# A change to a kernel

A Trainium2 kernel in Tile for eight cores. Each change is traced through the code before it is run; then its result is given, and at the end why.

## The inputs

From the reference program:

~~~python
kernel_name = 'mk_seq_preln_d1_jaxref_r8_f2696e'
_drawn_inputs = setup_float32
def setup_float32(seed: int=0):
    np.random.seed(seed)
    _w = jnp.asarray
    def _L0_attn_setup():
        import jax, jax.numpy as jnp
        import numpy as np
        NUM_HEADS = 16
        HIDDEN = 128
        HEAD = HIDDEN // NUM_HEADS
        key = jax.random.key(0)
        k1, k2 = jax.random.split(key)
        embeddings = jax.random.normal(k1, (4, 256, HIDDEN), dtype=jnp.float32)
        w_qkv = jax.random.normal(k2, (HIDDEN, 3 * HIDDEN), dtype=jnp.float32) * (1.0 / np.sqrt(HIDDEN))
        return {'embeddings': embeddings, 'w_qkv': w_qkv}
    _L0_attn_in = _L0_attn_setup()
    def _L0_ffn_setup():
        import jax, jax.numpy as jnp
        import numpy as np
        EPS = 1e-09
        key = jax.random.key(0)
        k1, k2, k3, k4 = jax.random.split(key, 4)
        B, T, H, D, E = (2, 256, 128, 128, 8)
        x = jax.random.normal(k1, (B, T, H), dtype=jnp.float32)
        gate_w = jax.random.normal(k2, (E, H), dtype=jnp.float32) * 0.02
        gate_up_proj = jax.random.normal(k3, (E, H, 2 * D), dtype=jnp.float32) * 0.02
        down_proj = jax.random.normal(k4, (E, D, H), dtype=jnp.float32) * 0.02
        return {'x': x, 'gate_w': gate_w, 'gate_up_proj': gate_up_proj, 'down_proj': down_proj}
    _L0_ffn_in = _L0_ffn_setup()
    _d = {'L0_attn_embeddings': _L0_attn_in['embeddings'], 'L0_attn_w_qkv': _L0_attn_in['w_qkv'], 'L0_ffn_gate_w': _L0_ffn_in['gate_w'], 'L0_ffn_gate_up_proj': _L0_ffn_in['gate_up_proj'], 'L0_ffn_down_proj': _L0_ffn_in['down_proj']}
    _x0 = _d['L0_attn_embeddings']
    _d['L0_attn_embeddings'] = jax.random.normal(jax.random.fold_in(jax.random.key(0), 1), (16, 512, 128), dtype=_x0.dtype)
    del _x0
    return _d
def setup_float32(seed=0):
    import zlib
    import numpy as np
    out = dict(_drawn_inputs(seed))
    spreads = {}
    factors = {'L0_ffn_gate_w': 8.0, 'L0_ffn_gate_up_proj': 8.0, 'L0_ffn_down_proj': 8.0}
    for name, (base, spread) in spreads.items():
        noise = np.random.default_rng([zlib.crc32(name.encode()), seed]).standard_normal(out[name].shape)
        drawn = base * np.exp(spread * noise) if base else spread * noise
        out[name] = jnp.asarray(drawn.astype(out[name].dtype))
    for name, factor in factors.items():
        out[name] = (out[name] * factor).astype(out[name].dtype)
    return out
def setup_inputs():
    return {k: jnp.asarray(v).astype(jnp.bfloat16) for k, v in setup_float32(0).items()}
~~~

## The kernel

This version passes the check below.

~~~python
import math
import concourse.bass as bass
from concourse import mybir
from concourse.masks import make_identity
F32 = mybir.dt.float32
BF16 = mybir.dt.bfloat16
ACT = mybir.ActivationFunctionType
ALU = mybir.AluOpType
AX = mybir.AxisListType
ENG = mybir.EngineType
NCORE = 8
H = 16
D = 8
HID = 128
NE = 8
SCALE = 1.0 / math.sqrt(128.0)
GROUPS = [list(range(8))]
BLOCKS = [(0, 0, 2), (0, 2, 2), (1, 0, 2), (1, 2, 2)]
def input_shard_spec():
    return {"L0_attn_embeddings": (("core_a", "core_b", "hbm"), None, None)}
def kernel(tc, ins, outs):
    nc = tc.nc
    x_d = ins["L0_attn_embeddings"]
    w_d = ins["L0_attn_w_qkv"]
    gw_d = ins["L0_ffn_gate_w"]
    gu_d = ins["L0_ffn_gate_up_proj"]
    dp_d = ins["L0_ffn_down_proj"]
    out_d = outs[0]
    PSUM = bass.MemoryType.PSUM
    DRAM = bass.MemoryType.DRAM
    with (
        tc.tile_pool(name="const", bufs=1) as cp,
        tc.tile_pool(name="work", bufs=2) as wp,
        tc.tile_pool(name="pt", bufs=5) as pp,
        tc.tile_pool(name="dr", bufs=2, space=DRAM) as drp,
        tc.tile_pool(name="ps_s", bufs=2, space=PSUM) as ps_s,
        tc.tile_pool(name="ps_f", bufs=1, space=PSUM) as ps_f,
        tc.tile_pool(name="ps_o", bufs=1, space=PSUM) as ps_o,
        tc.tile_pool(name="ps_m", bufs=1, space=PSUM) as ps_m,
    ):
        x_sb = cp.tile([128, 2, 4, HID], BF16, name="x_sb")
        xr = x_d.rearrange("b (p t) h -> p b t h", t=4)
        nc.sync.dma_start(out=x_sb[:, 0], in_=xr[:, 0])
        w_sb = cp.tile([128, 384], BF16, name="w_sb")
        nc.scalar.dma_start(out=w_sb[:], in_=w_d[:, :])
        nc.sync.dma_start(out=x_sb[:, 1], in_=xr[:, 1])
        gw_sb = cp.tile([NE, HID], BF16, name="gw_sb")
        nc.sync.dma_start(out=gw_sb[:], in_=gw_d[:, :])
        gu_sb = cp.tile([128, NE, 256], BF16, name="gu_sb")
        nc.sync.dma_start(out=gu_sb[:], in_=gu_d.rearrange("e h q -> h e q"))
        dp_sb = cp.tile([128, NE, HID], BF16, name="dp_sb")
        nc.sync.dma_start(out=dp_sb[:], in_=dp_d.rearrange("e q h -> q e h"))
        epsb = cp.tile([128, 1], F32, name="epsb")
        nc.vector.memset(epsb[:], 1e-5)
        idb = cp.tile([128, 128], BF16, name="idb")
        idf = cp.tile([128, 128], F32, name="idf")
        mask = cp.tile([128, H], F32, name="mask")
        nhalf = cp.tile([128, 8], F32, name="nhalf")
        vaug = cp.tile([128, 2, 4, H, 9], BF16, name="vaug")
        make_identity(nc, idb[:])
        nc.gpsimd.memset(mask[:], 1.0)
        nc.gpsimd.affine_select(
            out=mask[:], in_=mask[:], compare_op=ALU.is_ge, fill=0.0, base=0,
            pattern=[[-8, H]], channel_multiplier=1,
        )
        nc.gpsimd.affine_select(
            out=mask[:], in_=mask[:], compare_op=ALU.is_ge, fill=0.0, base=7,
            pattern=[[8, H]], channel_multiplier=-1,
        )
        nc.gpsimd.memset(nhalf[:], -0.5)
        nc.gpsimd.memset(vaug[:], 1.0)
        make_identity(nc, idf[:])
        kT = [cp.tile([128, 512], BF16, name=f"kT{b}") for b in range(2)]
        qT = [cp.tile([128, 512], BF16, name=f"qT{b}") for b in range(2)]
        qm = [[cp.tile([128, 512], BF16, name=f"qm{b}_{h}") for h in range(H)] for b in range(2)]
        xnT = [cp.tile([128, 512], BF16, name=f"xnT{b}") for b in range(2)]
        gwT = cp.tile([128, NE], F32, name="gwT")
        def ln_stats(src, nt):
            st = wp.tile([128, nt, 6], F32, name=f"st{nt}")
            mv = wp.tile([128, nt, 2], F32, name=f"mv{nt}")
            for t in range(nt):
                nc.vector.bn_stats(st[:, t, :], src[:, t, :])
            for t in range(nt):
                nc.vector.bn_aggr(mv[:, t, :], st[:, t, :])
            return mv
        def ln_rstd_pool(mv, nt):
            rs = wp.tile([128, nt], F32, name=f"rs{nt}")
            nc.gpsimd.tensor_scalar(rs[:], mv[:, :, 1], 1e-5, None, op0=ALU.add)
            nc.gpsimd.tensor_tensor(out=rs[:], in0=rs[:], in1=nhalf[:, :nt], op=ALU.pow)
            return rs
        def ln_rstd_act(mv, nt):
            rs = wp.tile([128, nt], F32, name=f"rs{nt}")
            nc.scalar.activation(rs[:], mv[:, :, 1], ACT.Sqrt, bias=epsb[:])
            nc.vector.reciprocal(rs[:], rs[:])
            return rs
        def ln_apply(xn, src, mv, rs, t):
            nc.vector.tensor_scalar(
                xn, src, mv[:, t, 0:1], rs[:, t : t + 1], op0=ALU.subtract, op1=ALU.mult
            )
        def stage_a(b):
            S = {}
            def stats():
                S["mv"] = ln_stats(x_sb[:, b], 4)
                S["rs"] = ln_rstd_act(S["mv"], 4) if b == 0 else ln_rstd_pool(S["mv"], 4)
                S["xn"] = wp.tile([128, 4, HID], BF16, name="xn")
            def trans():
                for t in range(4):
                    ln_apply(S["xn"][:, t, :], x_sb[:, b, t, :], S["mv"], S["rs"], t)
                tp = ps_m.tile([128, 512], BF16, name="tp", tag="m")
                for t in range(4):
                    nc.tensor.transpose(tp[:, t * 128 : (t + 1) * 128], S["xn"][:, t, :], idb[:])
                nc.vector.tensor_copy(xnT[b][:], tp[:])
            def qk():
                kp = ps_f.tile([128, 512], F32, name="kp", tag="f")
                nc.tensor.matmul(kp[:], w_sb[:, 128:256], xnT[b][:], start=True, stop=True)
                qp = ps_m.tile([128, 512], F32, name="qp", tag="m")
                nc.tensor.matmul(qp[:], w_sb[:, 0:128], xnT[b][:], start=True, stop=True)
                if b == 0:
                    nc.scalar.copy(kT[b][:], kp[:])
                else:
                    nc.vector.tensor_copy(kT[b][:], kp[:])
                nc.vector.tensor_copy(qT[b][:], qp[:])
            def v():
                vp = ps_f.tile([128, 4, H, D], F32, name="vp", tag="f")
                for t in range(4):
                    nc.tensor.matmul(
                        vp[:, t], xnT[b][:, t * 128 : (t + 1) * 128], w_sb[:, 256:384],
                        start=True, stop=True,
                    )
                nc.vector.tensor_copy(vaug[:, b, :, :, 0:8], vp[:])
            return stats, trans, qk, v
        def make_mask(b, h, eng):
            eng.tensor_scalar(
                qm[b][h][:], qT[b][:], mask[:, h : h + 1], 1.0, op0=ALU.mult, op1=ALU.mult
            )
        def attn_slot(blk, i, o_ps):
            b, t0, nt = BLOCKS[blk]
            q0, nq = t0 * 128, nt * 128
            nh = 2 // nt
            heads = [i * nh + j for j in range(nh)]
            s_ps = ps_s.tile([128, nh, 4, nq], F32, name=f"s_ps{nt}", tag="s")
            for j, h in enumerate(heads):
                for kc in range(4):
                    nc.tensor.matmul(
                        s_ps[:, j, kc], kT[b][:, kc * 128 : (kc + 1) * 128],
                        qm[b][h][:, q0 : q0 + nq], start=True, stop=True,
                    )
            p = pp.tile([128, nh, 4, nq], BF16, name=f"p{nt}", tag="p")
            nc.scalar.activation(p[:], s_ps[:], ACT.Exp, scale=SCALE)
            def pv():
                for j, h in enumerate(heads):
                    for qt in range(nt):
                        for kc in range(4):
                            nc.tensor.matmul(
                                o_ps[:, qt, h, :], p[:, j, kc, qt * 128 : (qt + 1) * 128],
                                vaug[:, b, kc, h, :],
                                start=(h == 0 and qt == 0 and kc == 0), stop=(kc == 3),
                                skip_group_check=True,
                            )
            return pv
        class Post:
            def __init__(self, blk, o_ps, last):
                self.b, self.t0, self.nt = BLOCKS[blk]
                self.o_ps, self.last = o_ps, last
                self.tok = self.nt * 128
                self.ne = 4 // self.nt
                self.gu, self.tbs = {}, {}
            def norm(self):
                nt, o_ps = self.nt, self.o_ps
                rec = wp.tile([128, nt, H], F32, name=f"rec{nt}")
                nc.vector.reciprocal(rec[:], o_ps[:, :, :, 8])
                ctx = wp.tile([128, nt, H, D], F32, name=f"ctx{nt}")
                nc.vector.tensor_tensor(
                    out=ctx[:], in0=o_ps[:, :, :, 0:8],
                    in1=rec[:].unsqueeze(3).to_broadcast([128, nt, H, D]), op=ALU.mult,
                )
                self.x1 = wp.tile([128, nt, HID], F32, name=f"x1{nt}", bufs=3)
                nc.vector.tensor_tensor(
                    out=self.x1[:], in0=ctx[:].rearrange("p t h d -> p t (h d)"),
                    in1=x_sb[:, self.b, self.t0 : self.t0 + nt, :], op=ALU.add,
                )
                self.mv = ln_stats(self.x1, nt)
                self.rs = ln_rstd_pool(self.mv, nt)
            def ln2(self):
                nt = self.nt
                h2 = wp.tile([128, nt, HID], F32, name=f"h2{nt}")
                for t in range(nt):
                    ln_apply(h2[:, t, :], self.x1[:, t, :], self.mv, self.rs, t)
                hp = ps_m.tile([128, nt * 128], F32, name=f"hp{nt}", tag="m")
                for t in range(nt):
                    nc.tensor.transpose(hp[:, t * 128 : (t + 1) * 128], h2[:, t, :], idf[:])
                self.h2T32 = wp.tile([128, nt * 128], F32, name=f"h2T32{nt}")
                nc.vector.tensor_copy(self.h2T32[:], hp[:])
                self.h2T = wp.tile([128, nt * 128], BF16, name=f"h2T{nt}")
                nc.vector.tensor_copy(self.h2T[:], self.h2T32[:])
            def logits(self):
                nt = self.nt
                bc = [128, nt, NE]
                lg = ps_m.tile([128, nt, NE], F32, name=f"lg{nt}", tag="m")
                for t in range(nt):
                    nc.tensor.matmul(
                        lg[:, t, :], self.h2T32[:, t * 128 : (t + 1) * 128], gwT[:],
                        start=True, stop=True,
                    )
                mx = wp.tile([128, nt], F32, name=f"mx{nt}")
                nc.vector.tensor_reduce(out=mx[:], in_=lg[:], op=ALU.max, axis=AX.X)
                self.sh = sh = wp.tile(bc, F32, name=f"sh{nt}")
                nc.vector.tensor_tensor(
                    out=sh[:], in0=lg[:], in1=mx[:].unsqueeze(2).to_broadcast(bc), op=ALU.subtract
                )
            def route(self):
                nt = self.nt
                bc = [128, nt, NE]
                pe = wp.tile(bc, F32, name=f"pe{nt}")
                nc.scalar.activation(pe[:], self.sh[:], ACT.Exp)
                sm = wp.tile([128, nt], F32, name=f"sm{nt}")
                nc.vector.tensor_reduce(out=sm[:], in_=pe[:], op=ALU.add, axis=AX.X)
                nc.vector.reciprocal(sm[:], sm[:])
                pn = wp.tile(bc, F32, name=f"pn{nt}")
                nc.vector.tensor_tensor(
                    out=pn[:], in0=pe[:], in1=sm[:].unsqueeze(2).to_broadcast(bc), op=ALU.mult
                )
                top = wp.tile([128, nt, 8], F32, name=f"top{nt}")
                for t in range(nt):
                    nc.vector.max(out=top[:, t, :], in_=pn[:, t, :])
                s2 = wp.tile([128, nt], F32, name=f"s2{nt}")
                nc.vector.scalar_tensor_tensor(
                    out=s2[:], in0=top[:, :, 0], scalar=1e-9, in1=top[:, :, 1],
                    op0=ALU.add, op1=ALU.add,
                )
                nc.vector.reciprocal(s2[:], s2[:])
                nc.vector.memset(top[:, :, 2:8], -1.0)
                rem = wp.tile(bc, F32, name=f"rem{nt}")
                for t in range(nt):
                    nc.vector.match_replace(
                        out=rem[:, t, :], in_to_replace=top[:, t, :],
                        in_values=pn[:, t, :], imm_value=0.0,
                    )
                sel = wp.tile(bc, F32, name=f"sel{nt}")
                nc.vector.tensor_tensor(out=sel[:], in0=pn[:], in1=rem[:], op=ALU.subtract)
                nc.vector.tensor_tensor(
                    out=sel[:], in0=sel[:], in1=s2[:].unsqueeze(2).to_broadcast(bc), op=ALU.mult
                )
                s3 = wp.tile([128, nt], F32, name=f"s3{nt}")
                nc.vector.tensor_reduce(out=s3[:], in_=sel[:], op=ALU.add, axis=AX.X)
                nc.vector.tensor_scalar(s3[:], s3[:], 1e-9, None, op0=ALU.add)
                nc.vector.reciprocal(s3[:], s3[:])
                self.r = wp.tile([128, NE, nt], BF16, name=f"r{nt}")
                nc.vector.scalar_tensor_tensor(
                    out=self.r[:].rearrange("p e t -> p t e"), in0=sel[:], scalar=0.5,
                    in1=s3[:].unsqueeze(2).to_broadcast(bc),
                    op0=ALU.mult, op1=ALU.mult,
                )
                self.c = wp.tile([128, NE, self.tok], BF16, name=f"c{nt}")
            def rbc_dma(self):
                nt = self.nt
                rt = ps_m.tile([NE * nt, 128], BF16, name=f"rt{nt}", tag="m")
                nc.tensor.transpose(rt[:], self.r[:].rearrange("p e t -> p (e t)"), idb[:])
                rts = wp.tile([NE * nt, 128], BF16, name=f"rts{nt}")
                nc.vector.tensor_copy(rts[:], rt[:])
                rd = drp.tile([NE * nt, 128], BF16, name=f"rd{nt}")
                nc.sync.dma_start(out=rd[:], in_=rts[:])
                self.rb = wp.tile([128, NE, self.tok], BF16, name=f"rb{nt}")
                nc.sync.dma_start(
                    out=self.rb[:].rearrange("p e q -> p (e q)"),
                    in_=rd[:].rearrange("a q -> (a q)").unsqueeze(0).to_broadcast([128, NE * self.tok]),
                )
            def rbc_pe(self):
                nt = self.nt
                self.rb = []
                for i in range(2 if nt == 1 else 4):
                    pool, tag = (ps_s, "s")
                    rb = pool.tile([128, self.ne, self.tok], F32, name=f"rbp{nt}", tag=tag)
                    for j in range(self.ne):
                        for t in range(nt):
                            e = i * self.ne + j
                            nc.tensor.matmul(
                                rb[:, j, t * 128 : (t + 1) * 128],
                                self.r[:, e, t : t + 1].to_broadcast([128, 128]), idb[:],
                                start=True, stop=True,
                            )
                    self.rb.append(rb)
            def gu_mm(self, i, w, tail=False):
                ne, tok = self.ne, self.tok
                if w == 0:
                    if tail:
                        gu = ps_s.tile([128, 2, ne, tok], F32, name=f"gut{self.nt}", tag="s")
                    else:
                        gu = ps_f.tile([128, 2, ne, tok], F32, name=f"gu{self.nt}", tag="f")
                    self.gu[i] = gu
                for j in range(ne):
                    nc.tensor.matmul(
                        self.gu[i][:, w, j], gu_sb[:, i * ne + j, w * 128 : (w + 1) * 128],
                        self.h2T[:], start=True, stop=True,
                    )
            def glu(self, i):
                ne, tok, gu = self.ne, self.tok, self.gu[i]
                th = wp.tile([128, ne, tok], BF16, name="th", tag="th")
                nc.scalar.activation(th[:], gu[:, 0], ACT.Tanh, scale=0.5)
                ta = wp.tile([128, ne, tok], BF16, name="ta", tag="ta")
                nc.vector.scalar_tensor_tensor(
                    out=ta[:], in0=th[:], scalar=1.0, in1=gu[:, 0], op0=ALU.add, op1=ALU.mult
                )
                tb = wp.tile([128, ne, tok], BF16, name="tb", tag="tb", bufs=6)
                nc.vector.tensor_tensor(out=tb[:], in0=ta[:], in1=gu[:, 1], op=ALU.mult)
                self.tbs[i] = tb
            def group(self, i, tail=False):
                self.gu_mm(i, 0, tail)
                self.gu_mm(i, 1, tail)
                self.glu(i)
            def scale(self, i, eng):
                sl = slice(i * self.ne, (i + 1) * self.ne)
                rb = self.rb[i][:] if isinstance(self.rb, list) else self.rb[:, sl, :]
                eng.tensor_tensor(out=self.c[:, sl, :], in0=self.tbs[i][:], in1=rb, op=ALU.mult)
            def down(self):
                for t in range(self.nt):
                    self.down_mm(t)
                self.emit()
            def down_mm(self, t):
                nt = self.nt
                if t == 0:
                    self.dn = ps_m.tile([128, nt, HID], F32, name=f"dn{nt}", tag="m")
                dn = self.dn
                if True:
                    for e in range(NE):
                        nc.tensor.matmul(
                            dn[:, t, :], self.c[:, e, t * 128 : (t + 1) * 128], dp_sb[:, e, :],
                            start=(e == 0), stop=(e == NE - 1),
                        )
            def emit(self):
                nt, dn = self.nt, self.dn
                ob = wp.tile([128, nt * HID], BF16, name=f"ob{nt}")
                nc.vector.tensor_tensor(
                    out=ob[:], in0=self.x1[:].rearrange("p t h -> p (t h)"),
                    in1=dn[:].rearrange("p t h -> p (t h)"), op=ALU.add,
                )
                every = wp.tile([128, NCORE, nt * HID], BF16, name=f"every{nt}")
                with tc.collective(replica_groups=GROUPS, shared_outs=[every[:]], sems=1) as cc:
                    (recv,) = cc.sems
                    inc = cc.remote_dma_broadcast_einops(
                        every[:], ob[:], remote_sem=recv, repeat="R p f -> S p R f"
                    )
                    cc.wait_inc(recv, inc, acquire=[every[:]])
                ov = out_d.rearrange("(r b) (p t) h -> b p r t h", b=2, t=4)
                nc.sync.dma_start(
                    out=ov[self.b, :, :, self.t0 : self.t0 + nt, :],
                    in_=every[:].rearrange("p r (t h) -> p r t h", h=HID),
                )
        a0 = stage_a(0)
        a1 = stage_a(1)
        slots = [(blk, i) for blk in range(len(BLOCKS)) for i in range(8 * BLOCKS[blk][2])]
        pending = []
        sched = {}
        def at(s, f):
            sched.setdefault(s, []).append(f)
        with tc.manual_schedule(engines={ENG.PE, ENG.Activation}):
            for f in a0[:3]:
                f()
            for h in range(3):
                make_mask(0, h, nc.vector)
            for s, (blk, i) in enumerate(slots):
                nt = BLOCKS[blk][2]
                if i == 0:
                    o_ps = ps_o.tile([128, nt, H, 9], F32, name=f"o_ps{nt}", tag="o")
                pv = attn_slot(blk, i, o_ps)
                if s == 0:
                    a0[3]()
                if s < 13:
                    make_mask(0, s + 3, nc.vector)
                if s == 2:
                    gwp = ps_m.tile([128, NE], BF16, name="gwp", tag="m")
                    nc.tensor.transpose(gwp[:], gw_sb[:], idb[0:NE, 0:NE])
                    nc.vector.tensor_copy(gwT[:], gwp[:])
                if s in (3, 5, 7, 9):
                    a1[(s - 3) // 2]()
                if 12 <= s < 28:
                    make_mask(1, s - 12, nc.gpsimd)
                if len(pending) == 2:
                    pending.pop(0)()
                pending.append(pv)
                for f in sched.pop(s, []):
                    f()
                if i == 8 * nt - 1 and blk < len(BLOCKS) - 1:
                    P = Post(blk, o_ps, False)
                    at(s + 2, P.norm)
                    at(s + 6, P.ln2)
                    at(s + 8, P.logits)
                    at(s + 10, P.route)
                    at(s + 14, P.rbc_dma)
                    for g in range(4 if nt == 2 else 2):
                        at(s + 9 + 3 * g, lambda P=P, g=g: P.gu_mm(g, 0))
                        at(s + 10 + 3 * g, lambda P=P, g=g: P.gu_mm(g, 1))
                        at(s + 11 + 3 * g, lambda P=P, g=g: P.glu(g))
                        at(s + 20 + g, lambda P=P, g=g: P.scale(g, nc.gpsimd))
                    for t in range(nt):
                        at(s + 25 + t, lambda P=P, t=t: P.down_mm(t))
                    at(s + 25 + nt, P.emit)
            for pv in pending:
                pv()
            for s in sorted(sched):
                for f in sched[s]:
                    f()
            P = Post(len(BLOCKS) - 1, o_ps, True)
            P.norm()
            P.ln2()
            P.logits()
            P.group(0, tail=True)
            P.group(1, tail=True)
            P.route()
            if P.nt == 2:
                P.group(2)
                P.group(3, tail=True)
            P.rbc_pe()
            for g in range(4 if P.nt == 2 else 2):
                P.scale(g, nc.vector)
            P.down()
~~~

## The check

Each version is built for the chip and then run in the instruction-level simulator with its race detector on. The run must end, and the outputs must be finite and agree with the reference within bounds. A version can fail by a data race, a semaphore race, a deadlock, NaN or inf, wrong values, a read of memory that it has not written, or a refusal by the build. The simulator fills memory that was never written with NaN and refuses most reads of bytes that still belong to an earlier tile. Tile gives a tile its slot at its first write; tiles of one tag take their slots in the order in which the code first writes them, while other ready work may be reordered; a deadlock over slots is found when the kernel is built.

## Change 1, to the kernel above

~~~diff
--- before.py
+++ after.py
@@ -34,7 +34,7 @@
         tc.tile_pool(name="pt", bufs=5) as pp,
         tc.tile_pool(name="dr", bufs=2, space=DRAM) as drp,
         tc.tile_pool(name="ps_s", bufs=2, space=PSUM) as ps_s,
-        tc.tile_pool(name="ps_f", bufs=1, space=PSUM) as ps_f,
+        tc.tile_pool(name="ps_f", bufs=2, space=PSUM) as ps_f,
         tc.tile_pool(name="ps_o", bufs=1, space=PSUM) as ps_o,
         tc.tile_pool(name="ps_m", bufs=1, space=PSUM) as ps_m,
     ):
@@ -163,7 +163,7 @@
                 self.b, self.t0, self.nt = BLOCKS[blk]
                 self.o_ps, self.last = o_ps, last
                 self.tok = self.nt * 128
-                self.ne = 4 // self.nt
+                self.ne = 2 // self.nt
                 self.gu, self.tbs = {}, {}
             def norm(self):
                 nt, o_ps = self.nt, self.o_ps
@@ -266,27 +266,24 @@
                     in_=rd[:].rearrange("a q -> (a q)").unsqueeze(0).to_broadcast([128, NE * self.tok]),
                 )
             def rbc_pe(self):
-                nt = self.nt
+                nt, n = self.nt, 2 * self.ne
                 self.rb = []
-                for i in range(2 if nt == 1 else 4):
-                    pool, tag = (ps_s, "s")
-                    rb = pool.tile([128, self.ne, self.tok], F32, name=f"rbp{nt}", tag=tag)
-                    for j in range(self.ne):
+                per = 4 // self.nt
+                for i in range(NE // per):
+                    rb = ps_s.tile([128, per, self.tok], F32, name=f"rbp{nt}", tag="s")
+                    for e in range(per):
                         for t in range(nt):
-                            e = i * self.ne + j
                             nc.tensor.matmul(
-                                rb[:, j, t * 128 : (t + 1) * 128],
-                                self.r[:, e, t : t + 1].to_broadcast([128, 128]), idb[:],
+                                rb[:, e, t * 128 : (t + 1) * 128],
+                                self.r[:, i * per + e, t : t + 1].to_broadcast([128, 128]), idb[:],
                                 start=True, stop=True,
                             )
-                    self.rb.append(rb)
-            def gu_mm(self, i, w, tail=False):
+                    self.rb += [rb[:, k * n : (k + 1) * n, :] for k in range(per // n)]
+            def gu_mm(self, i, w, gu=None):
                 ne, tok = self.ne, self.tok
                 if w == 0:
-                    if tail:
-                        gu = ps_s.tile([128, 2, ne, tok], F32, name=f"gut{self.nt}", tag="s")
-                    else:
-                        gu = ps_f.tile([128, 2, ne, tok], F32, name=f"gu{self.nt}", tag="f")
+                    if gu is None:
+                        gu = ps_f.tile([128, 2, ne, tok], F32, name=f"gu{self.nt}", tag="f")[:]
                     self.gu[i] = gu
                 for j in range(ne):
                     nc.tensor.matmul(
@@ -301,17 +298,23 @@
                 nc.vector.scalar_tensor_tensor(
                     out=ta[:], in0=th[:], scalar=1.0, in1=gu[:, 0], op0=ALU.add, op1=ALU.mult
                 )
-                tb = wp.tile([128, ne, tok], BF16, name="tb", tag="tb", bufs=6)
-                nc.vector.tensor_tensor(out=tb[:], in0=ta[:], in1=gu[:, 1], op=ALU.mult)
-                self.tbs[i] = tb
-            def group(self, i, tail=False):
-                self.gu_mm(i, 0, tail)
-                self.gu_mm(i, 1, tail)
+                if i % 2 == 0:
+                    self.tbs[i // 2] = wp.tile([128, 2, ne, tok], BF16, name="tb", tag="tb", bufs=6)
+                nc.vector.tensor_tensor(
+                    out=self.tbs[i // 2][:, i % 2], in0=ta[:], in1=gu[:, 1], op=ALU.mult
+                )
+            def group(self, i, gu=None):
+                self.gu_mm(i, 0, gu)
+                self.gu_mm(i, 1, gu)
                 self.glu(i)
             def scale(self, i, eng):
-                sl = slice(i * self.ne, (i + 1) * self.ne)
-                rb = self.rb[i][:] if isinstance(self.rb, list) else self.rb[:, sl, :]
-                eng.tensor_tensor(out=self.c[:, sl, :], in0=self.tbs[i][:], in1=rb, op=ALU.mult)
+                n = 2 * self.ne
+                sl = slice(i * n, (i + 1) * n)
+                rb = self.rb[i] if isinstance(self.rb, list) else self.rb[:, sl, :]
+                eng.tensor_tensor(
+                    out=self.c[:, sl, :], in0=self.tbs[i][:].rearrange("p a e q -> p (a e) q"),
+                    in1=rb, op=ALU.mult,
+                )
             def down(self):
                 for t in range(self.nt):
                     self.down_mm(t)
@@ -387,14 +390,17 @@
                     at(s + 8, P.logits)
                     at(s + 10, P.route)
                     at(s + 14, P.rbc_dma)
-                    for g in range(4 if nt == 2 else 2):
-                        at(s + 9 + 3 * g, lambda P=P, g=g: P.gu_mm(g, 0))
-                        at(s + 10 + 3 * g, lambda P=P, g=g: P.gu_mm(g, 1))
-                        at(s + 11 + 3 * g, lambda P=P, g=g: P.glu(g))
-                        at(s + 20 + g, lambda P=P, g=g: P.scale(g, nc.gpsimd))
+                    nu = 4 * nt
+                    for g in range(nu):
+                        k = s + 8 + (3 * g + 1) // 2
+                        at(k, lambda P=P, g=g: P.gu_mm(g, 0))
+                        at(k, lambda P=P, g=g: P.gu_mm(g, 1))
+                        at(k + 1, lambda P=P, g=g: P.glu(g))
+                    for g in range(nu // 2):
+                        at(max(s + 20, s + 8 + 3 * g + 4), lambda P=P, g=g: P.scale(g, nc.gpsimd))
                     for t in range(nt):
-                        at(s + 25 + t, lambda P=P, t=t: P.down_mm(t))
-                    at(s + 25 + nt, P.emit)
+                        at(s + 26 + t, lambda P=P, t=t: P.down_mm(t))
+                    at(s + 26 + nt, P.emit)
             for pv in pending:
                 pv()
             for s in sorted(sched):
@@ -404,13 +410,12 @@
             P.norm()
             P.ln2()
             P.logits()
-            P.group(0, tail=True)
-            P.group(1, tail=True)
+            for g in range(2 * P.nt):
+                P.group(g)
             P.route()
-            if P.nt == 2:
-                P.group(2)
-                P.group(3, tail=True)
+            for g in range(2 * P.nt, 4 * P.nt):
+                P.group(g)
             P.rbc_pe()
-            for g in range(4 if P.nt == 2 else 2):
+            for g in range(2 * P.nt):
                 P.scale(g, nc.vector)
             P.down()
~~~

### Trace

1. The hunks in order.
- Pools: `ps_f` goes from bufs=1 to bufs=2, tag "f".
- `Post.__init__`: `self.ne = 2 // self.nt`. With every block at nt=2, ne goes from 2 to 1.
- `rbc_pe`: per = 4 // 2 = 2, n = 2, four tiles of tag "s", and `self.rb` becomes a list of APs.
- `gu_mm`: `tail` becomes `gu=None`; the tile [128,2,1,256] F32 is taken from "f" as `[:]`.
- `glu`: `tb` becomes [128,2,1,256], shared by an even and an odd i.
- `scale`: indices run over pairs, and the input is rearranged.
- Schedule: eight gu units, new slot numbers, `down_mm` at s+26 and emit at s+28.
- Tail: eight groups, all in "f"; `scale` runs over four.

2. PSUM space, with 8 banks of 2 KiB per partition. `s_ps`: nh = 2//2 = 1, so [128,1,4,256] F32 is 4096 B, 2 banks, and two slots take 4. Tag "f": `kp` is 512 F32 = 2048 B, `vp` is 4·16·8 = 512 F32 = 2048 B, and `gu2` is now 2·1·256·4 = 2048 B. Before the change `gu2` was 2·2·256·4 = 4096 B, 2 banks in one slot. Two slots of 1 bank are 2 again. `o_ps` is 2·16·9·4 = 1152 B, 1 bank. Tag "m" is at most 2048 B (`qp`), 1 bank. Total 4+2+1+1 = 8, exactly the 8 banks the Trainium skill's PSUM page gives. It fits.

3. Does a matmul cross a bank or spoil an accumulation? In `gu_mm`, `self.gu[i][:, w, j]` with j=0 is 256 F32 at byte 0 (w=0) or 1024 (w=1), within one bank. Both have start=True and stop=True. The second start clears the bank's written bits, not its data, and the first product is already complete with no later addition. Nothing accumulates onto it, so the values stand. In `rbc_pe`, a [128,2,256] F32 tile is 2048 B with four single-shot products of 128 columns each; the same reasoning closes it.

4. Indices in `rbc_pe`: i runs 0..3, e runs 0..1, and the expert is `i * per + e`. i=0 gives 0,1; i=2 gives 4,5; i=3 gives 6,7. per // n = 2 // 2 = 1, so each tile adds `rb[:, 0:2, :]`, and `self.rb` has 4 entries. `scale(i)` uses sl = 2i..2i+2 and `self.rb[i]`: experts match. `isinstance(self.rb, list)` holds after `+=` on a list. In the DMA route `self.rb` is a tile and `self.rb[:, sl, :]` is [128,2,256].

5. Indices in `gu_mm`: expert `i * ne + j` = i, i in 0..7. `gu_sb[:, 7, 128:256]` is in range. `self.tbs[i // 2][:, i % 2]` is [128,1,256], and `ta`, `gu[:, 1]` are [128,1,256]. Pair k holds experts 2k and 2k+1. The rearrange "p a e q -> p (a e) q" with e=1 gives [128,2,256], merging strides 256 and 256. `self.c[:, sl, :]` agrees. Pair 3 has c[:,6:8]; all eight experts of `c` are written before `down_mm`.

6. Does an AP `gu` work where a tile stood? `self.gu[i][:, w, j]` on [128,2,1,256] gives [128,256]; `gu[:, 0]` gives [128,1,256]. Indexing an AP is ordinary slicing. VectorE reads `gu` from PSUM: the first op has in0=`th` in SBUF, in1=`gu[:,0]` in PSUM; the second has `ta` in SBUF and `gu[:,1]` in PSUM. That is one PSUM input each, as the PSUM page allows. In tail `scale`, tb is SBUF and rb PSUM on `nc.vector`. In the mid blocks `scale` runs on gpsimd with tb, rb and c all in SBUF. Legal.

7. The schedule for the first Post. slots: 4 blocks × 16; s = 15, 31, 47. k = s+8+(3g+1)//2: g=0 → s+8, 1 → s+10, 2 → s+11, 3 → s+13, 4 → s+14, 5 → s+16, 6 → s+17, 7 → s+19. glu falls at k+1, the last at s+20. Is `h2T` written before gu_mm at s+8? ln2 is at s+6. Is each `self.gu[i]` written before its glu? Yes, one step earlier. At s+11 g=1's glu (registered before g=2's matmuls) runs first; at s+14, g=3's glu precedes g=4's matmuls. At s+8 logits is registered before g=0; both need only h2T.

8. Slots of "f": g=2's first write needs g=0's release. g=0's glu is at s+9, before s+11. g=3 at s+13 needs g=1, whose glu is at s+11. g=7 at s+19 needs g=5, glu at s+17. Under manual PE and Activation order, no writer precedes its predecessor's reader. The first unit of block 0 comes at 23; a1's `kp` and `vp` (slots 5..9) are written and copied earlier.

9. Scale times: max(s+20, s+12+3g): g=0 → s+20, 1 → s+20, 2 → s+20, 3 → s+21. Pair 3 needs glu 7, at s+20. At s+20, glu 7 is registered before the scales anyway. rbc_dma at s+14 follows route at s+10, which allocates `c`. `down_mm` at s+26, s+27 follows s+21; emit is at s+28. The first block's emit is at 43.

10. Lifetimes across Posts: the next Post has norm at s'+2 = s+18, ln2 at s+22, logits s+24, route s+26. Tag "m" has one slot: `hp2` at s+22, `lg2` at s+24, `rt2` at s+30, and `dn2` first written at s+26, last read by emit at s+28. The next Post's route at s+26 uses no "m". `lg2` was read at s+24, before `dn2`; `rt2` at s+30 follows emit at s+28. No reversal. The first Post overlaps no later "m" user between 41 and 43.

11. `tb`, bufs=6, four tiles per Post. The first Post's tiles are written at s+9, s+12, s+15, s+18; the next's from s+25. Scales of the first finish at s+21, so slots are free. `h2T2`, bufs 2: last reader s+19. `x12`, bufs=3: emit at s+28, next norm s+18; at most two live. `c2`, bufs 2: allocated in route, read until s+27; next route's gpsimd writes come at s+36.

12. The third Post: s=47. Slots end at 63, that is s+16. Leftovers s+17..s+28 run in `sorted(sched)`: glu 5 and then gu g=6 at 64, glu 6 at 65, g=7 at 66, glu 7 at 67, scales 67 and 68, down 73, 74, emit 75. Then the tail P. At key s+16=63, sched.pop handled g=5's matmuls. No callback is added for a passed key.

13. Tail deadlock question: groups 0..7 in "f", each matmuls then Tanh on Activation, with two slots. group(2) waits for group(0)'s vector reads, which depend on Tanh 0, already issued. `route` sits after group(3), its Exp after Tanh 3 on Activation; Exp needs `sh`, from logits. `tb` slots: 4 new, previous Post's 4 released by scales; 6 available. `rbc_pe` takes four "s" tiles in two slots: rb 2 waits for scale(0) on vector, which needs rb 0, tbs[0], `c` — all available without PE work still to come, and PE's later work (down) is behind. rb 3 waits for scale(1).
The python writes rbc_pe before scale, but vector is outside the manual engines and its scale(0) does not depend on rb 2. The earlier code took four two-slot tiles the same way in the same order; here the dependence remains acyclic because the `tbs` inputs for pairs 0..3 come from groups issued on PE before `rbc_pe`, and rb 0 and rb 1 are written on PE before rb 2 and rb 3.

14. `self.gu[i]` for tail previously used "s"; those slots are now free after the last Exp. In SBUF `th` and `ta` halve to 512 B, while `tb` stays at 1024 B per slot. No growth.

15. Values: `scale` 0.5 in `self.r` and tanh form are unchanged. PSUM bank collision: the two w halves share a bank, and Tanh reading w=0 while PE writes w=1 is the hazard. In the new schedule both gu_mm precede glu, and the same-bank tracking Tile provides within a tensor orders ScalarE behind the PE writes. `th` must exist before `ta`, so ScalarE and VectorE reads of gu[:,0] follow each other.
VectorE's gu[:,1] read comes after ta. No two engines meet in the bank.

16. No fault found. The riskiest new access is the reuse of the two one-bank "f" slots, closed by `at(k + 1, lambda P=P, g=g: P.glu(g))`, which puts each reader before the unit two later. The second risk, the shared `tb` pair, is closed by scale 3 at s+21 after glu 7 at s+20. The forecast is that the version runs and agrees with the reference.

Verdict before the run: it passes the check (chance of passing: 87 in 100).

### Result

The version passed the check.

## Why change 1 passed

A near version deadlocked:

~~~text
concourse.bass_interp.DeadlockException: Deadlock detected!
Tile lg2_1056 (needed by I-1057, InstMatmult from kernel.py::201) is waiting for a slot of tag 'm' of pool 'ps_m' (bufs=1); all of that tag's slots are held by dn2_1047.
If the tiles on a line above must be live at the same time, raise bufs= for their tag or give some of them another tag.
Core 0, ins I-1058, InstMatmult from kernel.py::201 deadlocked waiting for instruction I-1057, InstMatmult from kernel.py::201 to start in instruction I-1058
Core 0, ins I-1060, InstTensorReduce from kernel.py::206 deadlocked waiting for instruction I-1058, InstMatmult from kernel.py::201 to complete in instruction I-1060
[cut]
~~~

From that version to this one:

~~~diff
--- before.py
+++ after.py
@@ -400,6 +400,6 @@
                         at(max(s + 20, s + 8 + 3 * g + 4), lambda P=P, g=g: P.scale(g, nc.gpsimd))
                     for t in range(nt):
-                        at(s + 24 + t, lambda P=P, t=t: P.down_mm(t))
-                    at(s + 24 + nt, P.emit)
+                        at(s + 26 + t, lambda P=P, t=t: P.down_mm(t))
+                    at(s + 26 + nt, P.emit)
             for pv in pending:
                 pv()
~~~

It holds because `dn2` has the only slot of tag "m" from the first `down_mm` until `emit` reads it, and no other "m" tile is first written in that span. The next Post's s' is s+16, so its `ln2` writes `hp2` at s+22, its `logits` writes `lg2` at s+24, and its `rbc_dma` writes `rt2` at s+30. `down_mm` runs at s+26 and s+27, and `emit` at s+28.

The near version put `down_mm(0)` at s+24, `down_mm(1)` at s+25 and `emit` at s+26. At s+24 the older Post's callback was registered first, so `dn2` took the slot before `lg2`. Under `manual_schedule` PE then met the `lg2` matmul ahead of `down_mm(1)`. `lg2` waited for `emit` to free `dn2`, `emit` needed `down_mm(1)`, and that stood behind `lg2` on PE. The message names both tiles: `lg2_1056` waits, `dn2_1047` holds. Which pair of Posts is likely the first two, at slot 39.

The rule comes from the message (bufs=1, slot held) and the code's order. The kernel before the change used s+25 to s+27, which also follows s+24. A build-time deadlock yields no program.

On a chip. No chip run of this version is shown, and a pass in the simulator leaves that open.

The trace in hindsight. Step 10 decided it: it placed `hp2`, `lg2`, `dn2` and `rt2` in order on the single "m" slot. Step 7 says of `logits` and g=0 that "both need only h2T", which is false: `logits` reads `self.h2T32` and `gwT`, and only `gu_mm` reads `h2T`. `ln2` at s+6 and slot 2 write those earlier, so the order stands. Step 8 is slightly false: "a1's `kp` and `vp` (slots 5..9)"; `a1[(s - 3) // 2]` puts them at 7 and 9, and 5 is `trans`, which uses "m". Step 13 says "four two-slot tiles"; the earlier code took four one-slot tiles from two slots. Step 14 says "`self.gu[i]` for tail previously used "s""; the removed `P.group(2)` used "f". Step 16 ranks "f" and `tb` riskiest, but the near run shows the single "m" slot to be the narrow place. The pass settles the slot doubts of steps 8, 10 and 13 for the checker.

To carry over. When overlapping work units share a one-slot tag under a manual engine order, list every tile of that tag with its first write and last read on one timeline, including the next unit's shift and the registration order within a slot, and check that no other first write falls inside a tile's span.
